# A change to a kernel

A Trainium2 kernel in raw Bass. Each change is traced through the code before it is run; then its result is given, and at the end why.

## The inputs

From the reference program:

~~~python
kernel_name = 'mk_decoder_preln_d1_seqx_r2_c53a22'
~~~

The reference program's inputs, by name, type and shape:

~~~text
x: float32 [8, 224, 512]
ctx_1024: float32 [8, 750, 512]
mask_BxS2_bk0: bool [8, 750]
L0_attn_qkv_w: float32 [768, 512]
L0_attn_qkv_alpha: float32 [768, 1]
L0_attn_bias_q: float32 [1, 16, 1, 1]
L0_attn_bias_k: float32 [1, 16, 1, 1]
L0_attn_q_alpha: float32 [1, 16, 1, 1]
L0_attn_q_zp: float32 [1, 16, 1, 1]
L0_attn_k_alpha: float32 [1, 16, 1, 1]
L0_attn_k_zp: float32 [1, 16, 1, 1]
L0_attn_v_alpha: float32 [1, 16, 1, 1]
L0_attn_v_zp: float32 [1, 16, 1, 1]
L0_attn_attn_alpha: float32 [1, 16, 1, 1]
L0_attn_attn_zp: float32 [1, 16, 1, 1]
L0_attn_proj_w: float32 [512, 256]
L0_attn_proj_b: float32 [512]
L0_attn_proj_alpha: float32 [512, 1]
L0_xattn_Wq: float32 [512, 32]
L0_xattn_bq: float32 [32]
L0_xattn_Wk: float32 [512, 32]
L0_xattn_bk: float32 [32]
L0_xattn_Wv: float32 [512, 32]
L0_xattn_bv: float32 [32]
L0_xattn_Wout: float32 [512, 512]
L0_xattn_bout: float32 [512]
L0_ffn_gamma: float32 [512]
L0_ffn_beta: float32 [512]
L0_ffn_Wr: float32 [512, 8]
L0_ffn_br: float32 [8]
L0_ffn_W1: float32 [8, 512, 2048]
L0_ffn_b1: float32 [8, 2048]
L0_ffn_W2: float32 [8, 2048, 512]
L0_ffn_b2: float32 [8, 512]
~~~

## The kernel

This version passes the check below. Parts that the changes do not touch are left out, as marked.

~~~python
from contextlib import ExitStack
import concourse.bass as bass
from concourse import mybir
F32 = mybir.dt.float32
F16 = mybir.dt.float16
BF16 = mybir.dt.bfloat16
I32 = mybir.dt.int32
U32 = mybir.dt.uint32
U8 = mybir.dt.uint8
ALU = mybir.AluOpType
ACT = mybir.ActivationFunctionType
AX = mybir.AxisListType
# ... lines 13 to 18 left out
class Uses:
    def __init__(self, order):
        self.bank, self.nth, self.per_batch = {}, {}, {}
# ... lines 22 to 25 left out
    def before(self, name, n):
        return n * self.per_batch[self.bank[name]] + self.nth[name]
    def upto(self, name, n):
        return n * self.per_batch[self.bank[name]] + self.nth[name] + 1
def decoder_layer(nc, A, out, scr):
    BATCH, SEQ, DIM = A["x"].shape
# ... lines 32 to 36 left out
    PT = SEQ // 2
    TILES = BATCH * 2
# ... lines 39 to 44 left out
    EXPERTS, _, FF = A["W1"].shape
    SCALE = float(HD) ** -0.5
    INV_SQRT_DIM = float(DIM) ** -0.5
    assert PT == 112 and KT == 125 and DIM == 512 and HD == 16 and XD == 32 and EXPERTS == 8
    SLOT = 128
# ... lines 50 to 55 stand in the diff
    NSTAGE = 2
    EACH = 2
    ATT = 16
    STEPS = ATT + 8
# ... lines 60 to 68 left out
    EARLY = EACH * (BATCH - 2)
# ... lines 70 to 85 left out
    U = Uses(order)
    with ExitStack() as ctx:
        def sb(name, shape, dt):
            return ctx.enter_context(nc.sbuf_tensor(name, shape, dt))
        def sem(name):
            return ctx.enter_context(nc.semaphore(name))
        B = [ctx.enter_context(nc.psum_tensor(f"bank{i}", [128, 512], F32)) for i in range(8)]
        filled = [sem(f"filled{i}") for i in range(8)]
        drained = [sem(f"drained{i}") for i in range(8)]
        ident = sb("ident", [128, 128], F32)
        ident16 = sb("ident16", [128, 128], F16)
        ones16 = sb("ones16", [128, 128], F16)
        onesf = sb("onesf", [128, 128], F32)
        tri16 = sb("tri16", [128, 128], F16)
# ... lines 100 to 137 left out
        wr = sb("wr", [128, C4, EXPERTS], F32)
        mask8 = sb("mask8", [BATCH * KC, KT], U8)
# ... lines 140 to 150 stand in the diff
            def take(self, parts, n, dt=F32):
                words = n if dt in (F32, I32, U32) else (n + 1) // 2
                t = self.whole[0:parts, self.at:self.at + words]
                self.at += words
                assert self.at <= self.whole.shape[1], self.at
                return t if dt == F32 else t.bitcast(dt)
        lent = Region(w_exp[:, 1].rearrange("p a f n -> p (a f n)").bitcast(F32))
# ... lines 158 to 172 left out
        work = sb("work", [128, WORK_WORDS], F32)
        own = Region(work[:, :])
# ... lines 175 to 178 left out
        xs = own.take(PT, 4 * DIM, F16).rearrange("p (j c) -> p j c", j=2)
        ptb = own.take(PT, PRING * 4 * PT, F16).rearrange("p (r k h t) -> p r k h t", r=PRING, k=2, h=2)
        late = Region(w_exp[:, 0, 0, EARLY:FC].rearrange("p f n -> p (f n)").bitcast(F32))
        E2 = late.take(128, KC * SEQ).rearrange("p (k t) -> p k t", k=KC)
        late = Region(w_exp[:, 0, 1, EARLY:FC].rearrange("p f n -> p (f n)").bitcast(F32))
        def tokens_last(region):
            return region.take(128, 2 * SEQ, F16).rearrange("p (o t) -> p o t", o=2)
        def tokens_first(region):
            return region.take(PT, 2 * CH, F16).rearrange("p (j c) -> p j c", j=2)
# ... lines 188 to 193 stand in the diff
        zq = own.take(XD, SEQ)
        qnat = own.take(PT, 2 * XD).rearrange("p (j d) -> p j d", j=2)
# ... lines 196 to 228 left out
        ffn = Region(work[:, :])
        xg = ffn.take(128, 2 * DIM, F16)
        xgT = ffn.take(128, 8 * 128, F16).rearrange("p (c t) -> p c t", c=8)
        h32 = ffn.take(128, 2 * 512).rearrange("p (r n) -> p r n", r=2)
# ... lines 233 to 251 stand in the diff
        y0 = fin.take(PT, NOUT * DIM).rearrange("p (r c) -> p r c", r=NOUT)
        y1 = fin.take(PT, NOUT * DIM).rearrange("p (r c) -> p r c", r=NOUT)
        rs = fin.take(PT, NOUT * DIM).rearrange("p (r c) -> p r c", r=NOUT)
        oo = fin.take(PT, NOUT * DIM).rearrange("p (r c) -> p r c", r=NOUT)
        crow = fin.take(2 * EXPERTS, DIM)
        coefT = stage[0:2 * EXPERTS].rearrange("p s n -> p (s n)")[:, 0:TILES * PT].rearrange("p (t n) -> p t n", t=TILES)
# ... lines 258 to 268 stand in the diff
        prep_v = sem("prep_v")
        prep_p = sem("prep_p")
# ... lines 271 to 291 left out
        res_ready = sem("res_ready")
        xn4_ready = sem("xn4_ready")
# ... lines 294 to 313 stand in the diff
        xT_ready = sem("xT_ready")
        h_filled = sem("h_filled")
# ... lines 316 to 325 stand in the diff
        res_loaded = [sem(f"res_loaded{r}") for r in range(NOUT)]
# ... lines 327 to 348 stand in the diff
        w2_all = A["W2"].rearrange("e (f p) m -> p e f m", p=128)
        places = [stage[:, k, :] for k in range(NSTAGE)] + more_stage
        def load_piece(sp, e, f, k):
            sp.dma_start(places[k][:, 0:C4 * 128].rearrange("p (e f c m) -> p e f c m", e=1, f=1, c=C4),
                         w1_all[:, bass.ds(e, 1), bass.ds(f, 1)]).then_inc(piece_loaded[k], 16)
            sp.dma_start(places[k][:, C4 * 128:PIECE].unsqueeze(1).unsqueeze(1),
                         w2_all[:, bass.ds(e, 1), bass.ds(f, 1)]).then_inc(piece_loaded[k], 16)
# ... lines 356 to 362 left out
        def wait_apart(eng, *waits):
            waits = [(s, eng.to_reg(value)) for s, value in waits]
            eng.wait_ge(loaded, LOADED)
            for s, value in waits:
                eng.wait_ge(s, value)
# ... lines 368 to 394 left out
        LOADED = 16 * len(loads)
        def splits(n):
# ... lines 397 to 424 stand in the diff
                with nc.allow_non_contiguous_dma(reason="small parameter vectors"):
                    sp.dma_start(dst, src).then_inc(loaded, 16)
            def load_x(n):
                sp.dma_start(x_in.unsqueeze(1), x_rows[:, bass.ds(n, 1)]).then_inc(x_loaded, 16)
            def load_ctx(n):
                sp.dma_start(ctx_in.unsqueeze(1), ctx_rows[:, bass.ds(n, 1)]).then_inc(ctx_loaded, 16)
            def load_residual(n):
                sp.dma_start(xpb.unsqueeze(1), x_rows[:, bass.ds(n, 1)]).then_inc(xr_loaded, 16)
# ... lines 433 to 444 stand in the diff
                if more:
                    last = ("ctxT", KC - 1)
                    sp.wait_ge(filled[U.bank[last]], U.upto(last, n))
                    load_ctx(n + 1)
                if more_x:
                    sp.wait_ge(normed[0], n + 2)
# ... lines 451 to 456 stand in the diff
            load_x(0)
# ... lines 458 to 473 stand in the diff
            sp.wait_ge(picked, BATCH)
# ... lines 475 to 487 stand in the diff
                        sp.wait_ge(split_done, e * FC + i * RING + k - (RING - 1))
                        load_piece(sp, e, i * RING + k, k)
            wait_apart(sp, (y_stored, 16 * first_tile(sp, EXPERTS)))
            sp.dma_start(crow[EXPERTS:2 * EXPERTS, :], A["b2"]).then_inc(b2_loaded, 16)
            with sp.Fori(0, TILES // NOUT) as i:
                for r in range(NOUT):
                    sp.wait_ge(c_drained, NOUT * i)
                    sp.dma_start(rs[:, r:r + 1], res_all[:, bass.ds(NOUT * i + r, 1)]).then_inc(res_loaded[r], 16)
                for r in range(NOUT):
                    sp.wait_ge(c_drained, NOUT * i + r + 1)
                    sp.dma_start(out_all[:, bass.ds(NOUT * i + r, 1)], oo[:, r:r + 1]).then_inc(out_stored[r], 16)
            for r in range(NOUT):
                sp.wait_ge(out_stored[r], 16 * TILES // NOUT)
        @block.gpsimd
        def _(pool):
            g = nc.gpsimd
            g.memset(ident[:, :], 0.0).then_inc(consts, 1)
            g.memset(sel32[:, :], 0.0).then_inc(consts, 1)
            g.memset(ones16[:, :], 1.0).then_inc(consts, 1)
            g.memset(onesf[:, :], 1.0).then_inc(consts, 1)
            g.memset(tri16[:, :], 1.0).then_inc(consts, 1)
            g.memset(heads_of[:, :, :], 1.0).then_inc(consts, 1)
            g.memset(powm[:, :], -0.5).then_inc(consts, 1)
            g.memset(nmagic[:, :], -MAGIC).then_inc(consts, 1)
            g.memset(powh[:, :], 0.5).then_inc(consts, 1)
            g.memset(kneg[:, :], 0.0).then_inc(consts, 1)
# ... lines 514 to 521 stand in the diff
            g.affine_select(out=tri16[:, :], in_=tri16[:, :], compare_op=ALU.is_ge, fill=0.0, base=-1,
# ... lines 523 to 537 stand in the diff
                g.tensor_scalar(ve[:, k], mv[:, k, :, 1], EPS_LN, None, ALU.add).then_inc(eps_added[k], 1)
                pool.wait_ge(eps_added[k], n + 1)
                g.tensor_tensor(rstd[:, k], ve[:, k], powm[0:PT, :], ALU.pow).then_inc(rstd_ready[k], 1)
            def split_piece(w, e, f):
                k = f % RING
                before = EARLY // NSTAGE if k < NSTAGE else 0
                i = before + e * (FC // RING) + f // RING - EARLY // RING
                wait_apart(pool, (piece_loaded[k], 32 * i + 32))
                g.tensor_scalar(w[:, 0, f, :], places[k], 1.0, 0.0, ALU.mult, ALU.add).then_inc(high_done, 1)
                wait_apart(pool, (high_done, e * FC + f + 1))
                g.tensor_tensor(w[:, 1, f, :], places[k], w[:, 0, f, :], ALU.subtract).then_inc(split_done, 1)
            def project(q, n, b):
                if q == LN_AT:
                    rstd_of(0, n)
            def context(q, n, b):
                pass
            def early(q, n, b):
# ... lines 555 to 566 left out
            def late(q, n, b):
# ... lines 568 to 578 left out
            def cross(q, n, b):
# ... lines 580 to 586 left out
                if q == 6:
                    pool.wait_ge(drained[U.bank["var"]], U.upto("var", n))
# ... lines 589 to 593 left out
                if q in SPLIT_AT and splits(n):
                    k = SPLIT_AT[q]
                    f = bass.ds(EACH * n + k, 1)
# ... lines 597 to 613 stand in the diff
                for f in range(FC):
                    split_piece(w_exp[:, place], e, f)
            split_expert(1, 1, True)
# ... lines 617 to 622 stand in the diff
            for i in range(TILES):
                r = i % NOUT
                if i >= NOUT:
                    pool.wait_ge(c_drained, i - NOUT + 1)
                for k, y in ((0, y0), (1, y1)):
                    g.indirect_dma_start(y[:, r], None, scr["y"],
                                         bass.IndirectOffsetOnAxis(ap=pos[:, i, k:k + 1], axis=0)).then_inc(y_gathered[r], 16)
        @block.scalar
        def _(act):
# ... lines 632 to 634 left out
            def open_(u, n):
                act.wait_ge(filled[U.bank[u]], U.upto(u, n))
                return B[U.bank[u]]
            def copy_out(u, n, dst, src):
                act.wait_ge(filled[U.bank[u]], U.upto(u, n))
                s.activation(dst, src, ACT.Copy).then_inc(drained[U.bank[u]], 1)
            def project(q, n, b):
# ... lines 642 to 655 left out
            def context(q, n, b):
# ... lines 657 to 667 left out
            def early(q, n, b):
                if 4 <= q < ATT + 4 and q % 2 == 0:
                    u = ("pt", q - 4)
                    if q - 4 >= PRING:
                        act.wait_ge(av_done, n * ATT + q - 4 - PRING + 1)
                    bank = open_(u, n)
                    s.activation(ptb[:, (q - 4) % PRING].rearrange("p k h t -> p (k h t)"), bank[0:PT, 0:4 * PT],
                                 ACT.Identity, bias=nmagic[0:PT, 0:1]).then_inc(drained[U.bank[u]], 1)
                if q in (14, 22):
                    copy_out(("oT", q // 8 - 1), n, oT, B[3][:, 0:2 * PT].rearrange("p (c t) -> p c t", c=2))
            def late(q, n, b):
                if q < ATT:
                    u = ("s", q)
                    act.wait_ge(nb_ready, n * ATT + q + 1)
                    if q >= PRING:
                        act.wait_ge(affine_done, n * ATT + q - PRING + 1)
                    bank = open_(u, n)
                    for h in range(2):
                        H = 2 * (q % 8) + h
                        last = s.activation(Eb[0:PT, q % PRING, h], bank[0:PT, h * SEQ:(h + 1) * SEQ], ACT.Exp,
                                            bias=nb[:, q, h:h + 1], scale=cH[:, H:H + 1],
                                            accum_out=sums[:, q, h:h + 1])
                    last.then_inc(drained[U.bank[u]], 1)
# ... lines 691 to 698 stand in the diff
                if q == 2:
                    copy_out(("x2T", 0), n, x2T[:, :, 0:PT], B[5][:, 0:4 * PT].rearrange("p (c t) -> p c t", c=C4))
                if q == 4:
                    bank = open_("q2", n)
                    s.activation(q2, bank[0:XD, 0:SEQ], ACT.Identity, bias=bq2[:, 0:1]).then_inc(drained[5], 1)
                if q == 8:
                    copy_out("qn", n, qn, B[5][0:XD, 0:SEQ])
                if 9 <= q < 12:
                    a = q - 9
                    bank = open_(("st", a), n)
                    for k in (2 * a, 2 * a + 1):
                        last = s.activation(E2[0:KT, k], bank[0:KT, k % 2 * SEQ:(k % 2 + 1) * SEQ], ACT.Exp,
                                            bias=mbias[:, bass.ds(n * KC + k, 1)])
                    last.then_inc(drained[5], 1)
                if q == 13:
# ... lines 714 to 720 stand in the diff
                if q == 23:
                    act.wait_ge(mlg_ready, n + 1)
                    for j in range(2):
# ... lines 724 to 734 stand in the diff
            with act.Fori(0, EXPERTS) as e:
                with act.Fori(first_tile(act, e), first_tile(act, e + 1)) as i:
# ... lines 737 to 746 left out
                    act.dma_start(y_all[:, bass.ds(i, 1)], ysb.unsqueeze(1)).then_inc(y_stored, 16)
            tiles = first_tile(act, EXPERTS)
            wait_apart(act, (y_stored, 16 * tiles), (xg_loaded, 16 * tiles + 32))
# ... lines 750 to 754 left out
        def _(pe):
# ... lines 756 to 783 left out
            def project(q, n, b):
# ... lines 785 to 809 left out
            def context(q, n, b):
# ... lines 811 to 837 left out
            def early(q, n, b):
                pass
            def late(q, n, b):
# ... lines 841 to 850 left out
                if 3 <= q < ATT + 3:
                    bank = open_(("pt", q - 3), n)
                    pe.wait_ge(p_ready, n * ATT + q - 3 + 1)
# ... lines 854 to 858 left out
                if 4 <= q < ATT + 4:
                    r = q - 4
                    if r == 0:
# ... lines 862 to 867 stand in the diff
                        H = 2 * (r % 8) + h
# ... lines 869 to 879 left out
                if q in (13, 21):
                    j = q // 8 - 1
                    pe.wait_ge(drained[4], U.upto(("o", j), n))
# ... lines 883 to 886 left out
                if q in (14, 22):
                    j = q // 8 - 1
                    bank = open_(("pj", j), n)
                    pe.wait_ge(drained[3], U.upto(("oT", j), n))
# ... lines 891 to 893 left out
            def cross(q, n, b):
# ... lines 895 to 954 left out
                if q == 21:
                    bank = open_("lg", n)
                    for j in range(2):
                        for c in range(C4):
# ... lines 959 to 977 stand in the diff
                for place in range(2):
                    e, w = 2 * m + place, w_exp[:, place]
                    wait_apart(pe, (split_done, e * FC + FC))
                    with pe.Fori(first_tile(pe, e), first_tile(pe, e + 1)) as i:
# ... lines 982 to 1012 left out
        def _(dve):
            v = nc.vector
            class Chain:
                def __init__(self, s, n, per_batch):
                    self.s, self.base, self.k = s, n * per_batch, 0
                def __call__(self, ins, plain=False):
                    self.k += 1
                    ins.then_inc(self.s, 1)
                    if plain:
                        wait_apart(dve, (self.s, self.base + self.k))
                    else:
                        dve.wait_ge(self.s, self.base + self.k)
            prep = sem("prep_chain")
            chained = [0]
            def link(ins):
                chained[0] += 1
                ins.then_inc(prep, 1)
                dve.wait_ge(prep, chained[0])
# ... lines 1031 to 1093 left out
            chains = {}
            def project(q, n, b):
# ... lines 1096 to 1126 left out
            def context(q, n, b):
# ... lines 1128 to 1138 left out
            def early(q, n, b):
# ... lines 1140 to 1164 left out
            def late(q, n, b):
# ... lines 1166 to 1179 left out
            def cross(q, n, b):
# ... lines 1181 to 1243 left out
                if q == 22:
                    v.tensor_tensor(lg, open_("lg", n)[0:PT, 0:2 * EXPERTS].rearrange("p (j e) -> p j e", j=2),
                                    brb[:, :].unsqueeze(1).to_broadcast([PT, 2, EXPERTS]), ALU.add).then_inc(drained[5], 1)
                    dve.wait_ge(drained[5], U.upto("lg", n))
                    v.tensor_reduce(mlg, lg, AX.X, ALU.max, negate=True).then_inc(mlg_ready, 1)
                if q == 23:
# ... lines 1250 to 1261 left out
                    v.tensor_copy(score[:, bass.ds(2 * n, 2), :], top8[:, :, 0:2])
                    for j in range(2):
                        for k in range(2):
                            last = v.tensor_scalar(pick[:, bass.ds(2 * n + j, 1), k, :], iota8[:, :].unsqueeze(1),
# ... lines 1266 to 1272 stand in the diff
                ins.then_inc(route, 1)
                if plain:
# ... lines 1275 to 1307 stand in the diff
            for step in (1, 2, 4):
# ... lines 1309 to 1327 stand in the diff
            dve.wait_ge(routed, 1)
            drain_xT(0)
            with dve.Fori(0, first_tile(dve, EXPERTS)) as i:
                for g in range(4):
# ... lines 1332 to 1337 left out
                    v.tensor_tensor(hTl[:, fs], h, hTh[:, fs], ALU.subtract).then_inc(hs_ready, 1)
# ... lines 1339 to 1364 left out
def kernel(**inputs):
# ... lines 1366 to 1371 left out
    for short, name in _INS.items():
        a = _np.ascontiguousarray(inputs[name])
        arrays[f"in_{short}_dram"] = a
        args[short] = nc.dram_tensor(f"in_{short}_dram", a.shape, _mybir.dt.from_np(a.dtype), kind="ExternalInput").ap()
    batch, seq, dim = args["x"].shape
    tokens = batch * seq
# ... lines 1378 to 1385 stand in the diff
    out = nc.dram_tensor("out_0_dram", (tokens, dim), _mybir.dt.float32, kind="ExternalOutput").ap()
    decoder_layer(nc, args, out, scr)
    r = _run(nc, [arrays], core_ids=[0])
    return r.results[0]["out_0_dram"].reshape(batch, seq, dim)
~~~

## The check

Each version is built for the chip and then run in the instruction-level simulator with its race detector on. The run must end, and the outputs must be finite and agree with the reference within bounds. A version can fail by a data race, a semaphore race, a deadlock, NaN or inf, wrong values, a read of memory that it has not written, or a refusal by the build. The simulator fills memory that was never written with NaN and refuses most reads of bytes that still belong to an earlier tile.

## Change 1, to the kernel above

~~~diff
--- before.py
+++ after.py
@@ -50,6 +50,10 @@
     PICKS = 2 * BATCH * SEQ
     FFN_TILES = PICKS // SLOT + EXPERTS
     FEWEST_TILES = PICKS // SLOT + 1
+    SLICE = 240
+    CAP = BATCH * SLICE
+    CAP_TILES = CAP // SLOT
+    assert SLICE > SEQ and CAP % SLOT == 0
     FC = FF // 128
     PIECE = C4 * 128 + DIM
     RING = 4
@@ -140,11 +144,11 @@
         maskf = sb("maskf", [BATCH * KC, KT], F32)
         mbias = sb("mbias", [KT, BATCH * KC], F32)
         w_exp = sb("w_exp", [128, 2, 2, FC, PIECE], F16)
-        zeros16 = w_exp[:, 0, 0, 0, :]
+        zeros16 = sb("zeros16", [128, 2 * DIM], F16)
         stage = sb("stage", [128, NSTAGE, PIECE], F32)
         pick = sb("pick", [PT, TILES, 2, EXPERTS], F32)
         score = sb("score", [PT, TILES, 2], F32)
-        WORK_WORDS = 9220
+        WORK_WORDS = 9290
         class Region:
             def __init__(self, whole):
                 self.whole, self.at = whole, 0
@@ -188,6 +192,10 @@
         qes, qos, kTs, vTs = [[tokens_last(r) for r in (own, late)] for _ in range(4)]
         vNs, vzs = [[tokens_first(r) for r in (own, late)] for _ in range(2)]
         covC = own.take(XD, XD)
+        marks = own.take(PT, 2 * EXPERTS, F16).rearrange("p (j e) -> p j e", j=2)
+        slot = own.take(PT, 2 * EXPERTS).rearrange("p (j e) -> p j e", j=2)
+        prod = own.take(PT, 4 * EXPERTS).rearrange("p (j k e) -> p j k e", j=2, k=2)
+        place_now = own.take(PT, 4, U32).rearrange("p (j k) -> p j k", j=2)
         ksum = own.take(2 * XD, 2)
         kshift = own.take(2 * XD, 1)
         q2 = own.take(XD, SEQ)
@@ -233,19 +241,21 @@
         hTh = ffn.take(128, FC * 128, F16).rearrange("p (f t) -> p f t", f=FC)
         hTl = ffn.take(128, FC * 128, F16).rearrange("p (f t) -> p f t", f=FC)
         ysb = ffn.take(128, DIM)
-        marks = ffn.take(PT, TILES * EXPERTS, F16)
-        cum = [ffn.take(PT, TILES * EXPERTS).rearrange("p (t e) -> p t e", t=TILES) for _ in range(2)]
-        cnt = ffn.take(PT, TILES * EXPERTS).rearrange("p (t e) -> p t e", t=TILES)
-        slot_of = ffn.take(PT, TILES * EXPERTS).rearrange("p (t e) -> p t e", t=TILES)
-        prod = ffn.take(PT, TILES * 2 * EXPERTS).rearrange("p (t k e) -> p t k e", t=TILES, k=2)
-        posf = ffn.take(PT, TILES * 2).rearrange("p (t k) -> p t k", t=TILES)
+        allp = ffn.take(PT, TILES * 2 * EXPERTS).rearrange("p (t k e) -> p t k e", t=TILES, k=2)
+        posy = ffn.take(PT, TILES * 2).rearrange("p (t k) -> p t k", t=TILES)
+        total = ffn.take(PT, EXPERTS)
         tot_i = ffn.take(PT, EXPERTS, I32)
         tl = ffn.take(PT, EXPERTS)
         ends = [ffn.take(PT, EXPERTS) for _ in range(2)]
         base = ffn.take(PT, EXPERTS)
-        base_row = ffn.take(PT, EXPERTS)
+        shift = ffn.take(PT, EXPERTS)
         zsel = ffn.take(EXPERTS, EXPERTS)
         zsum = ffn.take(EXPERTS, 1)
+        NTAB = FFN_TILES + 2
+        tile_no = ffn.take(1, NTAB * EXPERTS).rearrange("p (t e) -> p t e", e=EXPERTS)
+        past = ffn.take(1, NTAB * EXPERTS).rearrange("p (t e) -> p t e", e=EXPERTS)
+        skip = ffn.take(1, EXPERTS)
+        tile_f = ffn.take(1, NTAB)
         more_stage = [ffn.take(128, PIECE) for _ in range(RING - NSTAGE)]
         NOUT = 4
         fin = Region(work[:, :])
@@ -258,11 +268,14 @@
         coef = sb("coef", [PT, TILES, 2 * EXPERTS], F32)
         ssum = sb("ssum", [PT, TILES], F32)
         pos = sb("pos", [PT, TILES, 2], U32)
+        posf = sb("posf", [PT, TILES, 2], F32)
+        taken = sb("taken", [PT, EXPERTS], F32)
+        first_place = sb("first_place", [PT, EXPERTS], F32)
+        xg_tile = sb("xg_tile", [1, FFN_TILES + 2], I32)
         zero_at = sb("zero_at", [EXPERTS, 1], U32)
         tile_tab = sb("tile_tab", [1, EXPERTS + 1], I32)
         b1raw = sb("b1raw", [128, 128], F32)
         b1T = sb("b1T", [128, EXPERTS * FC], F32)
-        xs_back = lent.whole[0:PT, 0:TILES * DIM].bitcast(F16).rearrange("p (t c) -> p t c", t=TILES)
         print("left", nc.sbuf_bytes_remaining, own.at, ffn.at, fin.at, lent.at, raw_at, q_at, prep.at)
         loaded = sem("loaded")
         consts = sem("consts")
@@ -294,20 +307,23 @@
         xsh_ready = sem("xsh_ready")
         xs_ready = sem("xs_ready")
         res_stored = sem("res_stored")
-        xs_stored = sem("xs_stored")
         mlg_ready = sem("mlg_ready")
         pe_ready = sem("pe_ready")
         picked = sem("picked")
         va = sem("va")
         vb = sem("vb")
         xr_loaded = sem("xr_loaded")
-        zero_filled = sem("zero_filled")
+        zero_filled = [sem(f"zero_filled{b}") for b in range(2)]
+        y_zeroed = sem("y_zeroed")
+        batch_marked = sem("batch_marked")
+        place_filled = sem("place_filled")
+        place_drained = sem("place_drained")
+        vp = sem("vp")
+        placed = sem("placed")
         piece_loaded = [sem(f"piece_loaded{k}") for k in range(RING)]
         high_done = sem("high_done")
         split_done = sem("split_done")
-        marked = sem("marked")
         routed = sem("routed")
-        back_loaded = sem("back_loaded")
         scattered = sem("scattered")
         xg_loaded = sem("xg_loaded")
         xT_filled = sem("xT_filled")
@@ -316,10 +332,12 @@
         relu_done = sem("relu_done")
         hh_ready = sem("hh_ready")
         hs_ready = sem("hs_ready")
+        y_placed = sem("y_placed")
         y_filled = sem("y_filled")
         y_drained = sem("y_drained")
         y_stored = sem("y_stored")
         crow_loaded = sem("crow_loaded")
+        numbered = sem("numbered")
         b2_loaded = sem("b2_loaded")
         coef_filled = sem("coef_filled")
         coefT_ready = sem("coefT_ready")
@@ -327,22 +345,20 @@
         y_gathered = [sem(f"y_gathered{r}") for r in range(NOUT)]
         c_filled = sem("c_filled")
         c_drained = sem("c_drained")
-        route_filled = sem("route_filled")
         route = sem("route")
         out_stored = [sem(f"out_stored{r}") for r in range(NOUT)]
         vc = sem("vc")
         vx = sem("vx")
-        VA_STEPS, VB_STEPS, VC_STEPS, VX_STEPS = 3, 2 * ATT, 12, 1
+        VA_STEPS, VB_STEPS, VC_STEPS, VX_STEPS, VP_STEPS = 3, 2 * ATT, 12, 1, 3
         PREP_V = 5
-        CONSTS = 24
+        CONSTS = 26
         block = ctx.enter_context(nc.Block())
         x_rows = A["x"].rearrange("b (j p) c -> p b j c", p=PT)
         ctx_rows = A["ctx"].rearrange("b (k p) c -> p b k c", p=KT)
         res_rows = scr["res"].rearrange("(b j p) c -> p b j c", p=PT, j=2)
-        xs_rows = scr["xs"].rearrange("(b j p) c -> p b j c", p=PT, j=2)
-        xs_all = scr["xs"].rearrange("(t p) c -> p t c", p=PT)
         res_all = scr["res"].rearrange("(t p) c -> p t c", p=PT)
         out_all = out.rearrange("(t p) c -> p t c", p=PT)
+        xg_slices = scr["xg"].rearrange("(e b h p) c -> p e (b h) c", e=EXPERTS, b=BATCH, h=2)
         xg_all = scr["xg"].rearrange("(t p) c -> p t c", p=SLOT)
         y_all = scr["y"].rearrange("(t p) c -> p t c", p=SLOT)
         w1_all = A["W1"].rearrange("e (c p) (f m) -> p e f c m", p=128, m=128)
@@ -397,28 +413,35 @@
             return not isinstance(n, int) or n < BATCH - 2
         def first_tile(eng, e):
             return eng.value_load(tile_tab[0:1, bass.ds(e, 1)], min_val=0, max_val=FFN_TILES)
-        def pipeline(eng, early, late, context, cross, project):
-            def batch(n, b, first=False, last=False):
+        def pipeline(eng, early, late, context, cross, place, project):
+            def batch(n, b, cross_too=True, place_too=True, last=False):
                 for q in range(STEPS + 1):
                     if q < STEPS:
                         early(q, n, b)
                     if q > 0:
                         context(q - 1, n, b)
-                        if not first:
+                        if cross_too:
                             cross(q - 1, n - 1, 1 - b)
+                        if place_too:
+                            place(q - 1, n - 2, b)
                         if not last:
                             project(q - 1, n + 1, 1 - b)
                     if q < STEPS:
                         late(q, n, b)
             for q in range(STEPS):
                 project(q, 0, 0)
-            batch(0, 0, first=True)
-            with eng.Fori(0, (BATCH - 2) // 2) as m:
+            batch(0, 0, cross_too=False, place_too=False)
+            batch(1, 1, place_too=False)
+            with eng.Fori(1, BATCH // 2 - 1) as m:
+                batch(2 * m, 0)
                 batch(2 * m + 1, 1)
-                batch(2 * m + 2, 0)
+            batch(BATCH - 2, 0)
             batch(BATCH - 1, 1, last=True)
             for q in range(STEPS):
+                place(q, BATCH - 2, 0)
                 cross(q, BATCH - 1, 1)
+            for q in range(STEPS):
+                place(q, BATCH - 1, 1)
         @block.sync
         def _(sp):
             for k, (dst, src) in enumerate(loads):
@@ -433,12 +456,16 @@
             def store_batch(n, b):
                 sp.wait_ge(res_ready, n + 1)
                 sp.dma_start(res_rows[:, bass.ds(n, 1)], x1s[b].unsqueeze(1)).then_inc(res_stored, 16)
-                sp.wait_ge(xs_ready, n + 1)
-                sp.dma_start(xs_rows[:, bass.ds(n, 1)], xs.unsqueeze(1)).then_inc(xs_stored, 16)
             def load_early(i):
                 for k in range(EACH):
                     sp.wait_ge(split_done, i)
                     load_piece(sp, 0, i + k, k)
+            def fill_zeros(n, b):
+                if not (isinstance(n, int) and n == 0):
+                    sp.wait_ge(scattered, 64 * (n - 1))
+                for h in range(2):
+                    sp.dma_start(xg_slices[:, :, bass.ds(2 * n + h, 1), :].rearrange("p e u c -> p (e u) c"),
+                                 zeros16[0:SLICE // 2, :].unsqueeze(1).to_broadcast([SLICE // 2, EXPERTS, 2 * DIM])).then_inc(zero_filled[b], 16)
             def batch(n, b, more_x=True, more=True, before=True):
                 if before and more:
                     load_early(EACH * (n - 1))
@@ -451,6 +478,7 @@
                     load_x(n + 2)
                 if before:
                     store_batch(n - 1, 1 - b)
+                fill_zeros(n, b)
                 if more:
                     sp.wait_ge(x1_ready, 2 * (n + 1))
                     load_residual(n + 1)
@@ -458,16 +486,15 @@
             load_ctx(0)
             load_residual(0)
             sp.wait_ge(consts, CONSTS)
-            sp.dma_start(xg_all, zeros16.unsqueeze(1).to_broadcast([SLOT, FFN_TILES + 2, 2 * DIM])).then_inc(zero_filled, 16)
-            sp.dma_start(y_all[:, FEWEST_TILES:], zeros16.bitcast(F32).unsqueeze(1).to_broadcast(
-                [SLOT, FFN_TILES - FEWEST_TILES, DIM])).then_inc(zero_filled, 16)
+            sp.dma_start(y_all[:, FEWEST_TILES:], zeros16[:, :].bitcast(F32).unsqueeze(1).to_broadcast(
+                [SLOT, FFN_TILES - FEWEST_TILES, DIM])).then_inc(y_zeroed, 16)
             sp.wait_ge(normed[0], 1)
             load_x(1)
             batch(0, 0, before=False)
-            with sp.Fori(0, (BATCH - 4) // 2) as m:
+            batch(1, 1)
+            with sp.Fori(1, BATCH // 2 - 1) as m:
+                batch(2 * m, 0)
                 batch(2 * m + 1, 1)
-                batch(2 * m + 2, 0)
-            batch(BATCH - 3, 1)
             batch(BATCH - 2, 0, more_x=False)
             batch(BATCH - 1, 1, more_x=False, more=False)
             store_batch(BATCH - 1, 1)
@@ -475,13 +502,9 @@
             for f in range(EARLY, FC):
                 sp.wait_ge(split_done, EARLY)
                 if f % RING >= NSTAGE:
-                    sp.wait_ge(res_stored, 16 * BATCH)
-                    sp.wait_ge(xs_stored, 16 * BATCH)
+                    sp.wait_ge(placed, BATCH)
                 load_piece(sp, 0, f, f % RING)
             sp.wait_ge(res_stored, 16 * BATCH)
-            sp.wait_ge(xs_stored, 16 * BATCH)
-            sp.wait_ge(picked, BATCH)
-            sp.dma_start(xs_back, xs_all).then_inc(back_loaded, 16)
             with sp.Fori(1, EXPERTS) as e:
                 with sp.Fori(0, FC // RING) as i:
                     for k in range(RING):
@@ -514,8 +537,12 @@
             g.memset(kvN[:, :, 2 * XD:2 * XD + 1], 1.0).then_inc(consts, 1)
             g.iota(iota8[:, :], pattern=[[1, EXPERTS]], base=0, channel_multiplier=0,
                    allow_small_or_imprecise_dtypes=True).then_inc(consts, 1)
+            g.iota(first_place[:, :], pattern=[[CAP, EXPERTS]], base=1, channel_multiplier=0,
+                   allow_small_or_imprecise_dtypes=True).then_inc(consts, 1)
+            g.iota(taken[:, :], pattern=[[CAP, EXPERTS]], base=1, channel_multiplier=0,
+                   allow_small_or_imprecise_dtypes=True).then_inc(consts, 1)
             g.iota(parity_i[:, :], pattern=[[1, 1]], base=0, channel_multiplier=1).then_inc(consts, 1)
-            pool.wait_ge(consts, 13)
+            pool.wait_ge(consts, 15)
             g.memset(kneg[0:XD, :], -1.0 / CTX).then_inc(consts, 1)
             g.affine_select(out=ident[:, :], in_=ident[:, :], compare_op=ALU.not_equal, fill=1.0, base=0,
                             pattern=[[-1, 128]], channel_multiplier=1).then_inc(consts, 1)
@@ -523,15 +550,15 @@
                             pattern=[[1, 128]], channel_multiplier=-1).then_inc(consts, 1)
             g.affine_select(out=heads_of[:, :, :], in_=heads_of[:, :, :], compare_op=ALU.is_ge, fill=0.0,
                             base=0, pattern=[[128, 2], [1, 128]], channel_multiplier=-HD).then_inc(consts, 1)
-            pool.wait_ge(consts, 17)
+            pool.wait_ge(consts, 19)
             g.affine_select(out=heads_of[:, :, :], in_=heads_of[:, :, :], compare_op=ALU.is_ge, fill=0.0,
                             base=HD - 1, pattern=[[-128, 2], [-1, 128]], channel_multiplier=HD).then_inc(consts, 1)
             for a in range(128 // XD):
                 g.affine_select(out=sel32[:, :], in_=sel32[:, :], compare_op=ALU.not_equal, fill=1.0,
                                 base=-XD * a, pattern=[[-1, XD]], channel_multiplier=1).then_inc(consts, 1)
-                pool.wait_ge(consts, 19 + a)
+                pool.wait_ge(consts, 21 + a)
             g.tensor_copy(ident16[:, :], ident[:, :]).then_inc(consts, 1)
-            g.memset(zeros16, 0.0).then_inc(consts, 1)
+            g.memset(zeros16[:, :], 0.0).then_inc(consts, 1)
             pool.wait_ge(loaded, LOADED)
             def rstd_of(k, n):
                 wait_apart(pool, (stats[k], n + 1))
@@ -597,17 +624,20 @@
                     wait_apart(pool, (high_done, EACH * n + k + 1))
                     g.tensor_tensor(w_exp[:, 0, 1, f, :], stage[:, k:k + 1, :], w_exp[:, 0, 0, f, :],
                                     ALU.subtract).then_inc(split_done, 1)
-            pipeline(pool, early, late, context, cross, project)
+            def place(q, n, b):
+                if q == 5:
+                    pool.wait_ge(placed, n + 1)
+                    wait_apart(pool, (zero_filled[b], 16 * (n - b) + 32), (xs_ready, n + 1))
+                    for j in range(2):
+                        for k in range(2):
+                            g.indirect_dma_start(scr["xg"], bass.IndirectOffsetOnAxis(ap=place_now[:, j, k:k + 1], axis=0),
+                                                 xs[:, j], None).then_inc(scattered, 16)
+            pipeline(pool, early, late, context, cross, place, project)
             for i in range(EARLY, FC):
                 split_piece(w_exp[:, 0], 0, i)
-            pool.wait_ge(zero_filled, 32)
-            pool.wait_ge(back_loaded, 16)
-            pool.wait_ge(routed, 1)
-            for i in range(TILES):
-                for k in range(2):
-                    g.indirect_dma_start(scr["xg"], bass.IndirectOffsetOnAxis(ap=pos[:, i, k:k + 1], axis=0),
-                                         xs_back[:, i], None).then_inc(scattered, 16)
-            pool.wait_ge(scattered, 32 * TILES)
+            pool.wait_ge(placed, BATCH)
+            g.iota(tile_no, pattern=[[1, FFN_TILES + 2], [0, EXPERTS]], base=0, channel_multiplier=0,
+                   allow_small_or_imprecise_dtypes=True).then_inc(numbered, 1)
             def split_expert(e, place, first):
                 if not first:
                     wait_apart(pool, (y_filled, first_tile(pool, e - 1)))
@@ -617,6 +647,8 @@
             with pool.Fori(1, EXPERTS // 2) as m:
                 for place in range(2):
                     split_expert(2 * m + place, place, False)
+            pool.wait_ge(y_zeroed, 16)
+            pool.wait_ge(y_placed, 1)
             wait_apart(pool, (y_stored, 16 * first_tile(pool, EXPERTS)))
             g.indirect_dma_start(crow[0:EXPERTS, :], None, scr["y"],
                                  bass.IndirectOffsetOnAxis(ap=zero_at[:, :], axis=0)).then_inc(crow_loaded, 16)
@@ -691,8 +723,6 @@
             def cross(q, n, b):
                 if q in SPLIT_AT and splits(n):
                     k = SPLIT_AT[q]
-                    if k == 0:
-                        act.wait_ge(zero_filled, 32)
                     act.wait_ge(piece_loaded[k], 32 * (n + 1))
                     s.activation(w_exp[:, 0, 0, bass.ds(EACH * n + k, 1), :], stage[:, k:k + 1, :], ACT.Copy)\
                         .then_inc(high_done, 1)
@@ -714,7 +744,7 @@
                     copy_out("hT", n, hdT, B[5][0:XD, 0:SEQ])
                 if q == 19:
                     copy_out(("x4T", 0), n, x2T[:, :, 0:PT], B[5][:, 0:4 * PT].rearrange("p (c t) -> p c t", c=C4))
-                    act.wait_ge(xs_stored, 16 * n)
+                    act.wait_ge(scattered, 64 * n)
                     for j in range(2):
                         last = s.activation(xs[:, j, 0:DIM], x2n[:, j], ACT.Copy)
                     last.then_inc(xsh_ready, 1)
@@ -724,11 +754,16 @@
                         last = s.activation(pe8[:, j], lg[:, j], ACT.Exp, bias=mlg[:, j:j + 1],
                                             accum_out=psum8[:, j:j + 1])
                     last.then_inc(pe_ready, 1)
-            pipeline(act, early, late, context, cross, project)
-            act.wait_ge(scattered, 32 * TILES)
-            act.wait_ge(zero_filled, 32)
+            def place(q, n, b):
+                pass
+            pipeline(act, early, late, context, cross, place, project)
+            act.wait_ge(routed, 1)
+            act.wait_ge(scattered, 64 * BATCH)
+            for b in range(2):
+                act.wait_ge(zero_filled[b], 16 * BATCH)
             def load_xg(i):
-                act.dma_start(xg.unsqueeze(1), xg_all[:, bass.ds(i, 1)]).then_inc(xg_loaded, 16)
+                at = act.value_load(xg_tile[0:1, bass.ds(i, 1)], min_val=0, max_val=EXPERTS * CAP_TILES - 1)
+                act.dma_start(xg.unsqueeze(1), xg_all[:, bass.ds(at, 1)]).then_inc(xg_loaded, 16)
             load_xg(0)
             act.wait_ge(xT_filled, 1)
             load_xg(1)
@@ -862,6 +897,8 @@
                         pe.wait_ge(drained[7], U.upto("vN", n))
                     if r % 8 == 0:
                         open_(("o", r // 8), n)
+                    if r == 0 and not (isinstance(n, int) and n < 2):
+                        pe.wait_ge(place_drained, n - 1)
                     u = ("pt", r)
                     pe.wait_ge(drained[U.bank[u]], U.upto(u, n))
                     for h in range(2):
@@ -959,19 +996,30 @@
                             last = t.matmul(bank[0:PT, j * EXPERTS:(j + 1) * EXPERTS], x2T[:, c, j * PT:(j + 1) * PT], wr[:, c, :],
                                             start=(c == 0), stop=(c == C4 - 1))
                     close(last, "lg")
-            pipeline(pe, early, late, context, cross, project)
-            pe.wait_ge(picked, BATCH)
-            pe.wait_ge(marked, 1)
-            for i in range(8):
-                pe.wait_ge(drained[i], BATCH * U.per_batch[i])
-            t.matmul(B[0][0:PT, 0:TILES * EXPERTS], ones16[0:PT, 0:PT], marks, start=True, stop=True)
-            t.matmul(B[1][0:PT, 0:TILES * EXPERTS], tri16[0:PT, 0:PT], marks, start=True, stop=True).then_inc(route_filled, 1)
+            def place(q, n, b):
+                if q == 1:
+                    pe.wait_ge(batch_marked, n + 1)
+                    if isinstance(n, int) and n >= BATCH - 2:
+                        pe.wait_ge(drained[4], 2 * BATCH)
+                    else:
+                        pe.wait_ge(drained[4], U.before(("o", 0), n + 2))
+                    for j in range(2):
+                        for i in range(j + 1):
+                            t.matmul(B[4][0:PT, 8 * j:8 * j + 8], (tri16 if i == j else ones16)[0:PT, 0:PT], marks[:, i],
+                                     start=(i == 0), stop=(i == j))
+                    for i in range(2):
+                        last = t.matmul(B[4][0:PT, 16:24], ones16[0:PT, 0:PT], marks[:, i], start=(i == 0), stop=(i == 1))
+                    last.then_inc(place_filled, 1)
+            pipeline(pe, early, late, context, cross, place, project)
             def transpose_xg(i):
                 pe.wait_ge(xg_loaded, 16 * (i + 1))
                 pe.wait_ge(xT_ready, i)
                 for c in range(8):
                     last = t.transpose(B[4][:, :].bitcast(F16)[:, c * 128:(c + 1) * 128], xg[:, c * 128:(c + 1) * 128], ident16[:, :])
                 last.then_inc(xT_filled, 1)
+            for i in range(8):
+                pe.wait_ge(drained[i], BATCH * U.per_batch[i])
+            pe.wait_ge(place_drained, BATCH)
             pe.wait_ge(routed, 1)
             transpose_xg(0)
             with pe.Fori(0, EXPERTS // 2) as m:
@@ -1266,7 +1314,28 @@
                                                    idxf[:, j, k:k + 1], None, ALU.is_equal)
                     last.then_inc(picked, 1)
                     assert link.k == VC_STEPS, link.k
-            pipeline(dve, early, late, context, cross, project)
+            def place(q, n, b):
+                if q == 0:
+                    chains["vp"] = Chain(vp, n, VP_STEPS)
+                    two = pick[:, bass.ds(2 * n, 2)]
+                    dve.wait_ge(picked, n + 1)
+                    v.tensor_tensor(marks, two[:, :, 0, :], two[:, :, 1, :], ALU.add).then_inc(batch_marked, 1)
+                link = chains["vp"]
+                if q == 2:
+                    wait_apart(dve, (place_filled, n + 1))
+                    link(v.tensor_tensor(slot, B[4][0:PT, 0:16].rearrange("p (j e) -> p j e", j=2),
+                                         taken[:, :].unsqueeze(1).to_broadcast([PT, 2, EXPERTS]), ALU.add))
+                    v.tensor_tensor(taken[:, :], taken[:, :], B[4][0:PT, 16:24], ALU.add).then_inc(place_drained, 1)
+                if q == 3:
+                    two = pick[:, bass.ds(2 * n, 2)]
+                    for k in range(2):
+                        last = v.tensor_tensor(prod[:, :, k], two[:, :, k, :], slot, ALU.mult)
+                    link(last)
+                    link(v.tensor_reduce(posf[:, bass.ds(2 * n, 2), :], prod, AX.X, ALU.add))
+                    dve.wait_ge(scattered, 64 * n)
+                    v.tensor_copy(place_now, posf[:, bass.ds(2 * n, 2), :]).then_inc(placed, 1)
+                    assert link.k == VP_STEPS, link.k
+            pipeline(dve, early, late, context, cross, place, project)
             routing = [0]
             def link(ins, plain=False):
                 routing[0] += 1
@@ -1275,33 +1344,11 @@
                     wait_apart(dve, (route, routing[0]))
                 else:
                     dve.wait_ge(route, routing[0])
-            dve.wait_ge(picked, BATCH)
-            dve.wait_ge(xs_stored, 16 * BATCH)
+            dve.wait_ge(place_drained, BATCH)
+            dve.wait_ge(placed, BATCH)
             dve.wait_ge(res_stored, 16 * BATCH)
-            m3 = marks.rearrange("p (t e) -> p t e", t=TILES)
-            v.tensor_tensor(m3, pick[:, :, 0, :], pick[:, :, 1, :], ALU.add).then_inc(marked, 1)
-            link(v.tensor_tensor(ssum[:, :], score[:, :, 0], score[:, :, 1], ALU.add))
-            for k in range(2):
-                last = v.tensor_tensor(prod[:, :, k], pick[:, :, k, :], score[:, :, k:k + 1].to_broadcast([PT, TILES, EXPERTS]), ALU.mult)
-            link(last)
-            both = ssum[:, :].unsqueeze(2).to_broadcast([PT, TILES, EXPERTS])
-            v.tensor_copy(coef[:, :, EXPERTS:], both)
-            link(v.tensor_tensor(coef[:, :, 0:EXPERTS], both, prod[:, :, 0], ALU.subtract))
-            link(v.tensor_tensor(coef[:, :, 0:EXPERTS], coef[:, :, 0:EXPERTS], prod[:, :, 1], ALU.subtract))
-            dve.wait_ge(route_filled, 1)
-            counts = B[0][0:PT, 0:TILES * EXPERTS].rearrange("p (t e) -> p t e", t=TILES)
-            before = B[1][0:PT, 0:TILES * EXPERTS].rearrange("p (t e) -> p t e", t=TILES)
-            v.tensor_copy(cnt, counts)
-            link(v.tensor_copy(cum[0], counts))
-            a, b = cum
-            step = 1
-            while step < TILES:
-                v.tensor_copy(b[:, 0:step], a[:, 0:step])
-                link(v.tensor_tensor(b[:, step:], a[:, step:], a[:, 0:TILES - step], ALU.add))
-                a, b, step = b, a, 2 * step
-            link(v.tensor_tensor(slot_of, a, before, ALU.add))
-            v.tensor_tensor(slot_of, slot_of, cnt, ALU.subtract)
-            link(v.tensor_scalar(tot_i, a[:, TILES - 1], float(SLOT), None, ALU.add))
+            link(v.tensor_tensor(total, taken[:, :], first_place[:, :], ALU.subtract))
+            link(v.tensor_scalar(tot_i, total, float(SLOT), None, ALU.add))
             link(v.tensor_scalar(tot_i, tot_i, SLOT.bit_length() - 1, None, ALU.logical_shift_right))
             link(v.tensor_copy(tl, tot_i))
             a, b = tl, ends[0]
@@ -1309,19 +1356,35 @@
                 v.tensor_copy(b[:, 0:step], a[:, 0:step])
                 link(v.tensor_tensor(b[:, step:], a[:, step:], a[:, 0:EXPERTS - step], ALU.add))
                 a, b = b, (ends[1] if b is ends[0] else ends[0])
-            link(v.tensor_tensor(base, a, tl, ALU.subtract))
+            last_tile = a
+            dve.wait_ge(numbered, 1)
             v.memset(tile_tab[0:1, 0:1], 0)
-            v.tensor_copy(tile_tab[0:1, 1:], a[0:1, :])
-            link(v.tensor_scalar(base_row, base, float(SLOT), 1.0, ALU.mult, ALU.add))
+            v.tensor_copy(tile_tab[0:1, 1:], last_tile[0:1, :])
+            v.tensor_tensor(base, last_tile, tl, ALU.subtract)
+            v.tensor_scalar(skip, tl[0:1], -1.0, float(CAP_TILES), ALU.mult, ALU.add)
+            link(v.tensor_tensor(past, tile_no, last_tile[0:1].unsqueeze(1).to_broadcast([1, FFN_TILES + 2, EXPERTS]), ALU.is_ge))
+            link(v.tensor_tensor(past, past, skip.unsqueeze(1).to_broadcast([1, FFN_TILES + 2, EXPERTS]), ALU.mult))
+            link(v.tensor_reduce(tile_f, past, AX.X, ALU.add))
+            link(v.tensor_tensor(tile_f, tile_f, tile_no[:, :, 0], ALU.add))
+            v.tensor_scalar(xg_tile[:, :], tile_f, float(EXPERTS * CAP_TILES - 1), None, ALU.min).then_inc(routed, 1)
             v.tensor_tensor(zsel, base[0:EXPERTS], ident[0:EXPERTS, 0:EXPERTS], ALU.mult)
-            link(v.tensor_tensor(slot_of, slot_of, base_row.unsqueeze(1).to_broadcast([PT, TILES, EXPERTS]), ALU.add))
+            link(v.tensor_scalar(shift, base, float(SLOT), 1.0, ALU.mult, ALU.add))
             v.tensor_reduce(zsum, zsel, AX.X, ALU.add)
+            link(v.tensor_tensor(shift, shift, first_place[:, :], ALU.subtract))
+            v.tensor_scalar(zero_at[:, :], zsum, float(SLOT), None, ALU.mult)
             for k in range(2):
-                last = v.tensor_tensor(prod[:, :, k], pick[:, :, k, :], slot_of, ALU.mult)
+                last = v.tensor_tensor(allp[:, :, k], pick[:, :, k, :], shift.unsqueeze(1).to_broadcast([PT, TILES, EXPERTS]), ALU.mult)
             link(last)
-            v.tensor_scalar(zero_at[:, :], zsum, float(SLOT), None, ALU.mult)
-            link(v.tensor_reduce(posf, prod, AX.X, ALU.add))
-            v.tensor_copy(pos[:, :, :], posf).then_inc(routed, 1)
+            link(v.tensor_reduce(posy, allp, AX.X, ALU.add))
+            v.tensor_tensor(pos[:, :, :], posy, posf[:, :, :], ALU.add).then_inc(y_placed, 1)
+            link(v.tensor_tensor(ssum[:, :], score[:, :, 0], score[:, :, 1], ALU.add))
+            for k in range(2):
+                last = v.tensor_tensor(allp[:, :, k], pick[:, :, k, :], score[:, :, k:k + 1].to_broadcast([PT, TILES, EXPERTS]), ALU.mult)
+            link(last)
+            both = ssum[:, :].unsqueeze(2).to_broadcast([PT, TILES, EXPERTS])
+            v.tensor_copy(coef[:, :, EXPERTS:], both)
+            link(v.tensor_tensor(coef[:, :, 0:EXPERTS], both, allp[:, :, 0], ALU.subtract))
+            link(v.tensor_tensor(coef[:, :, 0:EXPERTS], coef[:, :, 0:EXPERTS], allp[:, :, 1], ALU.subtract))
             def drain_xT(i):
                 dve.wait_ge(xT_filled, i + 1)
                 v.tensor_copy(xgT, B[4][:, :].bitcast(F16).rearrange("p (c t) -> p c t", c=8)).then_inc(xT_ready, 1)
@@ -1378,8 +1441,7 @@
     slots = 2 * tokens + 128 * args["W1"].shape[0]
     scratch = {
         "res": ((tokens, dim), _mybir.dt.float32),
-        "xs": ((tokens, 2 * dim), _mybir.dt.float16),
-        "xg": ((slots + 256, 2 * dim), _mybir.dt.float16),
+        "xg": ((8 * 8 * 240, 2 * dim), _mybir.dt.float16),
         "y": ((slots, dim), _mybir.dt.float32),
     }
     scr = {k: nc.dram_tensor(f"scr_{k}", shape, dt, kind="Internal").ap() for k, (shape, dt) in scratch.items()}
~~~

### Trace

1. The diff in order.
 - Constants: SLICE 240, CAP, CAP_TILES.
 - SBUF: own `zeros16`; `WORK_WORDS` 9290; new `marks`, `slot`, `prod`, `place_now` in `own`; routing tiles in `ffn` recut; `posf`, `taken`, `first_place`, `xg_tile` added; `xs_back` dropped.
 - Semaphores: `zero_filled` becomes a pair; `y_zeroed`, `batch_marked`, `place_filled`, `place_drained`, `vp`, `placed`, `y_placed`, `numbered` come in. CONSTS is 26.
 - Pipeline: a `place` stage for batch n-2; batch 1 is peeled.
 - SP: `fill_zeros` per batch; store and reload of `xs` removed.
 - Pool: two iotas, scatters per batch, `tile_no`.
 - ACT: waits on `scattered`; `load_xg` goes through `xg_tile`.
 - PE: counts in B[4].
 - DVE: `place` and new routing arithmetic.
 - DRAM: `xg` has 15360 rows.

2. Sizes. The scratch fixes BATCH = 8. PICKS = 3584, FFN_TILES = 36, FEWEST_TILES = 29, CAP = 1920, CAP_TILES = 15. CAP/128 is exact and 8*1920 = 15360 rows, equal to the new shape. An expert receives at most 1792 rows, plus row 0 kept at zero. That fits in 1920.

3. Constants counter. Two iotas stand before `pool.wait_ge(consts, 15)`, formerly 13. The later thresholds 19 and `21 + a` also rise by two, and 24 becomes 26. This closes.

4. Work space. FC is 16, since EXPERTS * FC must fill the 128 rows of `b1raw`. In `ffn`, xg, xgT, h32, hTh, hTl and ysb end at 512+512+1024+1024+1024+512 = 4608. Routing tiles then run to 4864 (`allp`), 4896 (`posy`), 4961 (`zsum`), 5265 (`tile_no`), 5569 (`past`) and 5615 (`tile_f`). `more_stage` ends at 7663, below 9290. `own` grows by 8+16+32+4 = 60 words against 70 added, so its assert holds if it held before. Total SBUF grows by about 2.6 KiB; the total cannot be formed.

5. Zero rows against scatters. Fill n covers rows 240n to 240n+239 of each expert. Scatters of batches below n reach at most row 224n, because a batch adds at most 224 and numbering starts at 1. For n=1: 224 < 240. For n=7: 1568 < 1680. Scatter n reaches 224(n+1) < 240(n+1), so it needs fills 0..n. It waits on `zero_filled[b]` at 16(n-b)+32: n=0 gives 32, n=5 gives 96, n=7 gives 128. Fill n-1 was waited for by the preceding scatter. Could fill n add to the parity semaphore while fill n-2 is awaited? Fill n waits `scattered, 64 * (n - 1)`, meaning scatter n-2 has landed, and that one had already passed its wait. Counts are full, as the Trainium skill's DMA page demands of a shared semaphore.

6. Scatter counter. DVE writes `place_now` for n after `dve.wait_ge(scattered, 64 * n)`, and pool scatters n only after `placed` reaches n+1. Successive batches therefore never mix increments. ACT rewrites `xs` for batch n after `scattered, 64 * n`, and the scatter of n waits `xs_ready, n + 1`. Rewriting in the loop is ordered.

7. Is there a cycle? Scatter n-2 sits in pipeline pass n at stage 5. ACT's cross stage 19 for n-1 comes in that same pass, later, and needs scatters through n-2. SP issues fill n after storing res n-1 and waits for scatter n-2, whose fill was issued two SP batches earlier. In the tail, place 6 comes before cross 7 stage 19, and place 7 needs fill 7, which follows res 6 and scatter 5. No cycle appears.

8. Loops. Pipeline trips are 0, 1, m=1 (2,3), m=2 (4,5), 6, 7. Place runs on 0..5 inside and on 6, 7 after. SP also visits 0..7 once each, with `load_x(n+2)` for n = 0..5. Parity of place n-2 is b, matching the argument.

9. Bank 4. PE place n waits for `drained[4]` before ("o",0) of n+2, and that group opens at late stage 4 after `place_drained, n - 1`, where n is the pipeline batch: place n-2 is drained. In the tail the threshold is 16, consistent with two "o" drains per batch. Column groups 0:8, 8:16, 16:24 are closed one after another. Could a later start damage an earlier sum? It clears bits, not data, by the Trainium skill's PSUM page, and the earlier groups are finished. `marks` is rewritten only after DVE passed `place_filled` for the preceding batch.

10. DVE place chain. `slot` is linked before `taken` is overwritten. `prod` and the reduction into `posf` are linked too; with `slot` the three links equal VP_STEPS. `taken` is read again a batch later, after several waits on later DVE instructions. Each add has only one PSUM input.

11. Routing values. `total` = taken - first_place = count. Adding 128 and shifting by 7 gives ceil((count+1)/128). `past` times (15 - tiles) summed over finished experts, plus i, gives 15e + local tile. With counts 448 each, tiles are 4: entry 4 becomes 4+11 = 15, correct. The clamp 119 keeps the two extra entries inside. `pos` = base*128+1 - first_place + first_place + rank, correct; `zero_at` = base*128. `base` precedes several links before `zsel`; `zsum` and `zero_at` also have a link between.

12. Published tables. `routed` rides on `xg_tile`, after linked steps beyond `tile_tab`. ACT waits for it, for `scattered` 512 and for both `zero_filled` at 128. Pool's gathers wait for `y_placed`, `y_zeroed` and `y_stored`. `tile_no` has `numbered`. All readers are covered.

13. Borrowed expert memory. Formerly `xs_back` forced pool to wait before splitting expert 1; it is gone. Pieces of expert 1 load only after `res_stored` 128, and pool waits for `placed` 8 and each `piece_loaded`. Dropping the `zero_filled` wait in ACT's split is closed by `zeros16 = sb("zeros16", ...)`.

14. The risky place: after `placed` 8, DVE writes words from 4608 and SP loads `more_stage` at 5615..7663, while the last scatter may still read `xs` and `place_now`. Do they overlap? From the start S of `xs`, `place_now` lies roughly 2500 + 224*PRING words on. S and PRING stand in lines left out, as do the tiles after `qnat`. For an early S, `xs` lies below 4608, where nothing is written before ACT's wait for `scattered` 512. The position of `place_now` stays undecided, so no fault is established.

15. Weighing. No printed count, value or cycle fails. The riskiest new access is the last scatter's read of `xs`; ACT's `act.wait_ge(scattered, 64 * BATCH)` closes it for the low words, while the words above 4608 rest on the unseen layout. A data race there is the leading alternative. The forecast is a pass.

Verdict before the run: it passes the check (chance of passing: 62 in 100).

### Result

The version failed with a data race.

~~~text
RaceCondition: Single-core race (core 0)
READ(work) without proper synchronization with prior op WRITE(work) which is DVE instruction #1489, but this READ is only synchronized with DVE instructions through #1488. The current op is SDMA packets on SWDGE queue 0 (qPoolDynamic) engines 0,1,2,3,4,5,6,7,8,9,10,11,12,13,14,15 (#28 on engine 0).
Prior Instruction I-10439 : DVE TensorTensor wait:S[res_stored]>=128 out=[dt.float32@work_set+4896:[[9290, 112], [1, 8]]] in=[dt.float32@taken_set:[[8, 112], [1, 8]], dt.float32@first_place_set:[[8, 112], [1, 8]]] op=AluOpType.subtract  update:S[route]++1
Current Instruction I-1667 :  PL DMACopy out=[dt.float16@scr_xg_set:[[1024, 15360], [1, 1024]]] in=[dt.float16@work_set+8972:[[18580, 112], [1, 1024]], dt.uint32@work_set+7678:[[9290, 112], [1, 1]], R[Pool_last_index_1665]] queue=qPoolDynamic mode=Copy oob_is_err=True cce_op=AluOpType.bypass single_packet=False ant_dge_precooked=False  update:S[scattered]+=16
~~~

## Trying a fix

The message's DVE write is `total`, eight words at 4896 of `work`. The SWDGE read starts at float16 element 8972, word 4486, and takes 512 words, to 4997: half of `xs` feeding a scatter. `placed` 8 only permits the last scatter; DVE can pass it before that scatter has read. The moved routing needs `scattered` 512. Pool's `tile_no`, words 4961 to 5264, has the same slip. Two more waits were dropped: Pool's `first_tile` reads `tile_tab` with no wait for `routed`, and ACT stores y tiles from 29 on with no wait of its own for SP's zero write, now counted by `y_zeroed`. Waits before each access would order them; moving tiles would leave Pool's read of `tile_tab` open.

~~~diff
--- before.py
+++ after.py
@@ -637,6 +637,8 @@
                 split_piece(w_exp[:, 0], 0, i)
             pool.wait_ge(placed, BATCH)
+            pool.wait_ge(scattered, 64 * BATCH)
             g.iota(tile_no, pattern=[[1, FFN_TILES + 2], [0, EXPERTS]], base=0, channel_multiplier=0,
                    allow_small_or_imprecise_dtypes=True).then_inc(numbered, 1)
+            pool.wait_ge(routed, 1)
             def split_expert(e, place, first):
                 if not first:
@@ -760,4 +762,5 @@
             act.wait_ge(routed, 1)
             act.wait_ge(scattered, 64 * BATCH)
+            act.wait_ge(y_zeroed, 16)
             for b in range(2):
                 act.wait_ge(zero_filled[b], 16 * BATCH)
@@ -1347,4 +1350,5 @@
             dve.wait_ge(place_drained, BATCH)
             dve.wait_ge(placed, BATCH)
+            dve.wait_ge(scattered, 64 * BATCH)
             dve.wait_ge(res_stored, 16 * BATCH)
             link(v.tensor_tensor(total, taken[:, :], first_place[:, :], ALU.subtract))
~~~

Eight batches of four scatters give 512, so DVE and Pool write only after every read of `xs` has finished. Pool issues all scatters before its new waits and raises `numbered` before it waits for `routed`, so no cycle appears. `y_zeroed` receives exactly 16 from an SP transfer issued early. No space changes. The remaining risk is a second overlap in the left-out layout, or a wait that formerly ordered some other access; a pass is more likely. Chance of passing: 80 in 100.

The patched version passed the check.

The pass bears out the race on `total`: the patch cures it and keeps the direct scatters. It was not run on a chip. Pool's waits before `tile_no` and before `first_tile`, and ACT's on `y_zeroed`, were not tested alone, so no run proves them. SP's first loads into `more_stage` still wait for `placed`, not for the last scatter. They write words 5615 to 7662. By the addresses in the message, `xs` ends at word 5509 at the latest and `place_now` begins no lower than 7675, so they touch neither. DVE's routing and Pool's split of expert 1 lose their overlap with the last scatter. Pool's `routed` wait could stand after `split_expert(1, 1, True)`, before the loop that calls `first_tile`.

## Why change 1 failed

The deciding rule is in the code and the message: bytes may be reused only once their last reader has completed. A semaphore that says the reader may start, as `placed` does, gives no such order.

The passing kernel also laid `ffn` over `work`, but DVE first waited `dve.wait_ge(xs_stored, 16 * BATCH)`. A chip could be harmed too: the Trainium skill's overview says engines synchronize only through semaphores, and floats could land in token rows before they are scattered (not run).

The trace in hindsight. Step 14 went wrong. It asked the right question, then wrote "The position of `place_now` stays undecided, so no fault is established", and step 15 forecast a pass. It treated an overlap as harmless until proven, and for an early start it put all of `xs` below 4608, where the run shows it reaching past that word. The exact start of `xs` is unprinted, but the deleted `dve.wait_ge(xs_stored, 16 * BATCH)` stood just before DVE's first `ffn` write, and its replacement named no completion of the new reader. Step 15's `act.wait_ge(scattered, 64 * BATCH)` orders ACT, not DVE's earlier tiles.

Step 12 is also false in "All readers are covered". The diff deletes Pool's `pool.wait_ge(routed, 1)`, yet `split_expert` still calls `first_tile(pool, e - 1)`, which loads from `tile_tab`. Nothing printed orders that load after DVE's write. The patched version restores the wait on Pool. SP's `first_tile` has no direct wait, but it comes after SP's waits on `split_done`, which Pool now raises for the later experts only after its own wait. No run shown reports this fault.

The step also missed that ACT used to wait for the zero write into `y` through `zero_filled` 32. The change moved that write to `y_zeroed`, for which only Pool waited. The patched version adds ACT's wait.

To carry over. When a change replaces a store-and-reload by a direct read of a buffer whose region is reused, find every deleted wait on the old reader. Then require that each write to the bytes that the new reader uses comes after that reader's completion, for example by a wait of the writing engine or through other waits that already follow that completion.
